# Packing of the first group's pair products into x1: SP move order, a joint-slot move set, and the matching ACT waits

A Trainium2 kernel in raw Bass, reviewed for correctness before it was run.

## The reference

~~~python
import numpy as np
import jax
import jax.numpy as jnp
def _softmax(x, axis=-1):
    return jax.nn.softmax(x, axis=axis)
def _gelu(x):
    return jax.nn.gelu(x, approximate=True)
def _silu(x):
    return jax.nn.silu(x)
def _sigmoid(x):
    return jax.nn.sigmoid(x)
def _layernorm(x, axis=-1, eps=1e-05):
    m = jnp.mean(x, axis=axis, keepdims=True)
    v = jnp.var(x, axis=axis, keepdims=True)
    return (x - m) / jnp.sqrt(v + eps)
def _scatter_add(tgt, idx, src, axis=0):
    return tgt.at[idx].add(src)
def _segment_sum(src, seg, n):
    return jax.ops.segment_sum(src, seg, n)
kernel_name = 'mk_dlrm_tower_d1_rec_r8_579097'
def setup_inputs(seed: int=0):
    np.random.seed(seed)
    _w = jnp.asarray
    def _rec_inputs():
        import jax
        import jax.numpy as jnp
        _tk = jax.random.key(seed)
        ids = jnp.stack([jax.random.randint(jax.random.fold_in(_tk, 200 + f), (2048,), 0, v, jnp.int32) for f, v in enumerate([1250, 12500, 1250, 1250, 125000, 1250, 1000, 1000, 1250, 1000, 12500, 12500, 1000, 1250, 1000, 1000, 1250, 1000, 1000, 1250, 1000, 1000, 12500, 1250, 12500, 12500])], axis=1)
        tbl_0 = 0.05 * jax.random.normal(jax.random.fold_in(_tk, 500 + 0), (1250, 128), jnp.float32)
        tbl_1 = 0.05 * jax.random.normal(jax.random.fold_in(_tk, 500 + 1), (12500, 128), jnp.float32)
        tbl_2 = 0.05 * jax.random.normal(jax.random.fold_in(_tk, 500 + 2), (1250, 128), jnp.float32)
        tbl_3 = 0.05 * jax.random.normal(jax.random.fold_in(_tk, 500 + 3), (1250, 128), jnp.float32)
        tbl_4 = 0.05 * jax.random.normal(jax.random.fold_in(_tk, 500 + 4), (125000, 128), jnp.float32)
        tbl_5 = 0.05 * jax.random.normal(jax.random.fold_in(_tk, 500 + 5), (1250, 128), jnp.float32)
        tbl_6 = 0.05 * jax.random.normal(jax.random.fold_in(_tk, 500 + 6), (1000, 128), jnp.float32)
        tbl_7 = 0.05 * jax.random.normal(jax.random.fold_in(_tk, 500 + 7), (1000, 128), jnp.float32)
        tbl_8 = 0.05 * jax.random.normal(jax.random.fold_in(_tk, 500 + 8), (1250, 128), jnp.float32)
        tbl_9 = 0.05 * jax.random.normal(jax.random.fold_in(_tk, 500 + 9), (1000, 128), jnp.float32)
        tbl_10 = 0.05 * jax.random.normal(jax.random.fold_in(_tk, 500 + 10), (12500, 128), jnp.float32)
        tbl_11 = 0.05 * jax.random.normal(jax.random.fold_in(_tk, 500 + 11), (12500, 128), jnp.float32)
        tbl_12 = 0.05 * jax.random.normal(jax.random.fold_in(_tk, 500 + 12), (1000, 128), jnp.float32)
        tbl_13 = 0.05 * jax.random.normal(jax.random.fold_in(_tk, 500 + 13), (1250, 128), jnp.float32)
        tbl_14 = 0.05 * jax.random.normal(jax.random.fold_in(_tk, 500 + 14), (1000, 128), jnp.float32)
        tbl_15 = 0.05 * jax.random.normal(jax.random.fold_in(_tk, 500 + 15), (1000, 128), jnp.float32)
        tbl_16 = 0.05 * jax.random.normal(jax.random.fold_in(_tk, 500 + 16), (1250, 128), jnp.float32)
        tbl_17 = 0.05 * jax.random.normal(jax.random.fold_in(_tk, 500 + 17), (1000, 128), jnp.float32)
        tbl_18 = 0.05 * jax.random.normal(jax.random.fold_in(_tk, 500 + 18), (1000, 128), jnp.float32)
        tbl_19 = 0.05 * jax.random.normal(jax.random.fold_in(_tk, 500 + 19), (1250, 128), jnp.float32)
        tbl_20 = 0.05 * jax.random.normal(jax.random.fold_in(_tk, 500 + 20), (1000, 128), jnp.float32)
        tbl_21 = 0.05 * jax.random.normal(jax.random.fold_in(_tk, 500 + 21), (1000, 128), jnp.float32)
        tbl_22 = 0.05 * jax.random.normal(jax.random.fold_in(_tk, 500 + 22), (12500, 128), jnp.float32)
        tbl_23 = 0.05 * jax.random.normal(jax.random.fold_in(_tk, 500 + 23), (1250, 128), jnp.float32)
        tbl_24 = 0.05 * jax.random.normal(jax.random.fold_in(_tk, 500 + 24), (12500, 128), jnp.float32)
        tbl_25 = 0.05 * jax.random.normal(jax.random.fold_in(_tk, 500 + 25), (12500, 128), jnp.float32)
        _rk = jax.random.fold_in(_tk, 7)
        r_dense_features = 7.22013e-05 + 1.00017 * jax.random.normal(jax.random.fold_in(_rk, 101), (2048, 128), jnp.float32)
        W_top1 = 0.0456912 * jax.random.normal(jax.random.fold_in(_tk, 801), (479, 512), jnp.float32)
        W_top2 = 0.0441942 * jax.random.normal(jax.random.fold_in(_tk, 802), (512, 256), jnp.float32)
        W_top3 = 0.0625 * jax.random.normal(jax.random.fold_in(_tk, 803), (256, 1), jnp.float32)
        b_top1 = jnp.zeros((512,), jnp.float32)
        b_top2 = jnp.zeros((256,), jnp.float32)
        return (r_dense_features, ids, tbl_0, tbl_1, tbl_2, tbl_3, tbl_4, tbl_5, tbl_6, tbl_7, tbl_8, tbl_9, tbl_10, tbl_11, tbl_12, tbl_13, tbl_14, tbl_15, tbl_16, tbl_17, tbl_18, tbl_19, tbl_20, tbl_21, tbl_22, tbl_23, tbl_24, tbl_25, W_top1, b_top1, W_top2, b_top2, W_top3)
    r_dense_features, ids, tbl_0, tbl_1, tbl_2, tbl_3, tbl_4, tbl_5, tbl_6, tbl_7, tbl_8, tbl_9, tbl_10, tbl_11, tbl_12, tbl_13, tbl_14, tbl_15, tbl_16, tbl_17, tbl_18, tbl_19, tbl_20, tbl_21, tbl_22, tbl_23, tbl_24, tbl_25, W_top1, b_top1, W_top2, b_top2, W_top3 = _rec_inputs()
    def _L0_rec_setup():
        import jax, jax.numpy as jnp
        import numpy as np
        FEATURE_NUM = 27
        key = jax.random.key(seed)
        k1, k2 = jax.random.split(key)
        B, N, D = (8192, FEATURE_NUM - 1, 128)
        dense_features = jax.random.normal(k1, (B, D), dtype=jnp.float32)
        sparse_features = jax.random.normal(k2, (B, N, D), dtype=jnp.float32)
        return {'dense_features': dense_features, 'sparse_features': sparse_features}
    _L0_rec_all = _L0_rec_setup()
    _L0_rec_in = {k: v for k, v in _L0_rec_all.items() if k in ()}
    del _L0_rec_all
    return {'r_dense_features': r_dense_features, 'ids': ids, 'tbl_0': tbl_0, 'tbl_1': tbl_1, 'tbl_2': tbl_2, 'tbl_3': tbl_3, 'tbl_4': tbl_4, 'tbl_5': tbl_5, 'tbl_6': tbl_6, 'tbl_7': tbl_7, 'tbl_8': tbl_8, 'tbl_9': tbl_9, 'tbl_10': tbl_10, 'tbl_11': tbl_11, 'tbl_12': tbl_12, 'tbl_13': tbl_13, 'tbl_14': tbl_14, 'tbl_15': tbl_15, 'tbl_16': tbl_16, 'tbl_17': tbl_17, 'tbl_18': tbl_18, 'tbl_19': tbl_19, 'tbl_20': tbl_20, 'tbl_21': tbl_21, 'tbl_22': tbl_22, 'tbl_23': tbl_23, 'tbl_24': tbl_24, 'tbl_25': tbl_25, 'W_top1': W_top1, 'b_top1': b_top1, 'W_top2': W_top2, 'b_top2': b_top2, 'W_top3': W_top3}
def reference(r_dense_features, ids, tbl_0, tbl_1, tbl_2, tbl_3, tbl_4, tbl_5, tbl_6, tbl_7, tbl_8, tbl_9, tbl_10, tbl_11, tbl_12, tbl_13, tbl_14, tbl_15, tbl_16, tbl_17, tbl_18, tbl_19, tbl_20, tbl_21, tbl_22, tbl_23, tbl_24, tbl_25, W_top1, b_top1, W_top2, b_top2, W_top3):
    import jax
    import jax.numpy as jnp
    def _L0_rec_ref(dense_features, sparse_features):
        import jax, jax.numpy as jnp
        import numpy as np
        FEATURE_NUM = 27
        combined = jnp.concatenate([dense_features[:, None, :], sparse_features], axis=1)
        interactions = jnp.einsum('bfd,bgd->bfg', combined, combined)
        iu, ju = jnp.triu_indices(FEATURE_NUM, k=1)
        return interactions[:, iu, ju]
    e = jnp.stack([tbl_0[ids[:, 0]], tbl_1[ids[:, 1]], tbl_2[ids[:, 2]], tbl_3[ids[:, 3]], tbl_4[ids[:, 4]], tbl_5[ids[:, 5]], tbl_6[ids[:, 6]], tbl_7[ids[:, 7]], tbl_8[ids[:, 8]], tbl_9[ids[:, 9]], tbl_10[ids[:, 10]], tbl_11[ids[:, 11]], tbl_12[ids[:, 12]], tbl_13[ids[:, 13]], tbl_14[ids[:, 14]], tbl_15[ids[:, 15]], tbl_16[ids[:, 16]], tbl_17[ids[:, 17]], tbl_18[ids[:, 18]], tbl_19[ids[:, 19]], tbl_20[ids[:, 20]], tbl_21[ids[:, 21]], tbl_22[ids[:, 22]], tbl_23[ids[:, 23]], tbl_24[ids[:, 24]], tbl_25[ids[:, 25]]], axis=1)
    z = _L0_rec_ref(r_dense_features, e)
    z = z.reshape(z.shape[0], -1)
    h = jnp.concatenate([z, r_dense_features], axis=1)
    h = jnp.maximum(h @ W_top1 + b_top1, 0.0)
    h = jnp.maximum(h @ W_top2 + b_top2, 0.0)
    y = h @ W_top3
    return y
_drawn_inputs = setup_inputs
def setup_inputs(seed=0):
    import zlib
    import numpy as np
    out = dict(_drawn_inputs(seed))
    spreads = {'b_top1': (0.0, 0.1), 'b_top2': (0.0, 0.1)}
    factors = {}
    for name, (base, spread) in spreads.items():
        noise = np.random.default_rng([zlib.crc32(name.encode()), seed]).standard_normal(out[name].shape)
        drawn = base * np.exp(spread * noise) if base else spread * noise
        out[name] = jnp.asarray(drawn.astype(out[name].dtype))
    for name, factor in factors.items():
        out[name] = (out[name] * factor).astype(out[name].dtype)
    return out
~~~

## The kernel before

This version passed the check below.

~~~python
import concourse.bass as bass
from concourse import mybir
from contextlib import ExitStack
BATCH = 2048
DIM = 128
TABLE_ROWS = [1250, 12500, 1250, 1250, 125000, 1250, 1000, 1000, 1250, 1000, 12500, 12500, 1000,
              1250, 1000, 1000, 1250, 1000, 1000, 1250, 1000, 1000, 12500, 1250, 12500, 12500]
N_TABLES = len(TABLE_ROWS)
FEATURES = N_TABLES + 1
HIDDEN1 = 512
HIDDEN2 = 256
TILE = 128
N_TILES = BATCH // TILE
SLOTS = 2
GROUPS = N_TILES // SLOTS
GCOLS = SLOTS * TILE
N_ONEHOT = 7
N_EXTRA = 2
SMALL = min(TABLE_ROWS)
SMALL_TABLES = [f for f in range(N_TABLES) if TABLE_ROWS[f] == SMALL]
ONEHOT_TABLES, EXTRA_TABLES = SMALL_TABLES[:N_ONEHOT], SMALL_TABLES[N_ONEHOT:N_ONEHOT + N_EXTRA]
GATHERED_TABLES = [f for f in range(N_TABLES) if f not in ONEHOT_TABLES + EXTRA_TABLES] + EXTRA_TABLES
N_GATHERED = len(GATHERED_TABLES)
TABLE_ORDER = GATHERED_TABLES + ONEHOT_TABLES
SPLIT = N_GATHERED + 1
OH_ROWS = 8
OH_PARTS = SMALL // OH_ROWS
OH_PER_BANK = 512 // GCOLS
PER_BANK = 512 // TILE
T_BATCHES = -(-SPLIT // PER_BANK)
assert T_BATCHES == -(-(SPLIT - N_EXTRA) // PER_BANK)
ONEHOT_BUFS = 3
BANK_BATCHES = [(T_BATCHES + 1) // 2, T_BATCHES // 2]
ROWS = 32
PACK = 128 // ROWS
GMM = TILE // PACK
CHUNK = 8
CHUNKS = GMM // CHUNK
PAIR_G = FEATURES - 1
PAIRS = FEATURES * (FEATURES - 1) // 2
PAIR_KT = -(-PAIRS // 128)
PAIR_ROWS = PAIRS // PAIR_KT
BLOCK_KT = -(-PAIR_G // PACK)
KT1 = PAIR_KT + 1
M1 = HIDDEN1 // 128
M2 = HIDDEN2 // 128
UNIT = OH_ROWS * DIM
W1_UNITS = KT1 * HIDDEN1 // UNIT
UNITS = N_EXTRA + N_ONEHOT + W1_UNITS + M1 * HIDDEN2 // UNIT
STAGES = PAIR_G * GCOLS // UNIT
def pair_moves():
    moves, left = [], list(range(PAIR_G))
    for kt in range(PAIR_KT):
        row = 0
        for f in list(left):
            if row + PAIR_G - f <= PAIR_ROWS:
                moves.append((f, kt, row))
                row += PAIR_G - f
                left.remove(f)
        assert row == PAIR_ROWS
    return moves
MOVES = pair_moves()
def w1_rows():
    unused = [0] * (128 - PAIR_ROWS)
    rows = []
    for kt in range(PAIR_KT):
        for f, tile, _ in MOVES:
            if tile == kt:
                rows += [pair_row(f, g) for g in range(f, PAIR_G)]
        rows += unused
    return rows + list(range(PAIRS, PAIRS + DIM))
def extra(q):
    return N_EXTRA if isinstance(q, int) and q == 0 else 0
def products_before(q):
    return 0 if isinstance(q, int) and q == 0 else N_ONEHOT * q + N_EXTRA
def product_banks(q):
    return -(-(N_ONEHOT + extra(q)) // OH_PER_BANK)
def product_banks_before(q):
    return 0 if isinstance(q, int) and q == 0 else product_banks(1) * (q - 1) + product_banks(0)
def batches_after(q, i):
    return [k for k in range(T_BATCHES) if max(0, N_ONEHOT + extra(q) - 1 - T_BATCHES + k) == i]
def pair_row(f, g):
    place = [0] + [t + 1 for t in TABLE_ORDER]
    i, j = sorted((place[f], place[g + 1]))
    return i * (2 * FEATURES - i - 1) // 2 + j - i - 1
def build(nc, dense, dense_t, ids, tables, w1, w1_blocks, b1, w2, b2, w3, out):
    fp32 = mybir.dt.float32
    fp32r = mybir.dt.float32r
    i32 = mybir.dt.int32
    ALU = mybir.AluOpType
    ACT = mybir.ActivationFunctionType
    dense_v = dense.rearrange("(p t) d -> p t d", t=N_TILES)
    ids_v = ids.rearrange("(p t) f -> p (t f)", t=N_TILES)
    out_v = out.rearrange("(p t) o -> p (t o)", t=N_TILES)
    ctx = ExitStack()
    with ctx:
        def sb(name, shape, dt=fp32):
            return ctx.enter_context(nc.sbuf_tensor(name, shape, dt))
        def pb(name, shape):
            return ctx.enter_context(nc.psum_tensor(name, shape, fp32))
        def sem(name):
            return ctx.enter_context(nc.semaphore(name))
        ids_all = sb("ids_all", [128, N_TILES * N_TABLES], i32)
        ids_tile = sb("ids_tile", [128, SLOTS, N_GATHERED], i32)
        ids_cast = sb("ids_cast", [128, SLOTS, N_EXTRA + N_ONEHOT], fp32r)
        emb = sb("emb", [128, SLOTS, N_GATHERED, DIM])
        dns = sb("dns", [128, SLOTS, DIM])
        featT = sb("featT", [128, SLOTS, TILE, ROWS])
        gram_all = sb("gram", [128, PAIR_G * GCOLS])
        gram = gram_all[0:PAIR_G, :].rearrange("f (g n) -> f g n", g=PAIR_G)
        stage = gram_all[:, 0:STAGES * UNIT].rearrange("p (i n) -> p i n", i=STAGES)
        table_high = sb("table_high", [OH_PARTS, N_ONEHOT, OH_ROWS * DIM], fp32r)
        table_low = sb("table_low", [OH_PARTS, N_ONEHOT, OH_ROWS * DIM], fp32r)
        row_id_int = sb("row_id_int", [128, OH_ROWS], i32)
        row_id = sb("row_id", [128, OH_ROWS])
        x1 = sb("x1", [128, KT1, GCOLS])
        x1_high = sb("x1_high", [128, KT1, GCOLS], fp32r)
        x1_low = sb("x1_low", [128, KT1, GCOLS], fp32r)
        h1 = sb("h1", [128, 2, GCOLS])
        h2 = h1
        h1_high = sb("h1_high", [128, M1, GCOLS], fp32r)
        h1_low = sb("h1_low", [128, M1, GCOLS], fp32r)
        y = sb("y", [128, N_TILES])
        w1_high = sb("w1_high", [128, KT1, HIDDEN1], fp32r)
        w1_low = sb("w1_low", [128, KT1, HIDDEN1], fp32r)
        w2_high = sb("w2_high", [128, M1, HIDDEN2], fp32r)
        w2_low = sb("w2_low", [128, M1, HIDDEN2], fp32r)
        w3_sb = sb("w3_sb", [128, M2])
        b1_sb = sb("b1_sb", [128, M1])
        b2_sb = sb("b2_sb", [128, M2])
        ident = sb("ident", [128, 128])
        ident_r = sb("ident_r", [128, 128], fp32r)
        with nc.sbuf_tensor("onehot", [128, ONEHOT_BUFS, OH_ROWS, GCOLS], fp32r) as onehot:
            pass
        w1_quads = sb("w1_quads", [128, BLOCK_KT, HIDDEN1])
        blocks = emb[:, 0, 0:BLOCK_KT * SLOTS, :].rearrange("p (k b) n -> p k (b n)", b=SLOTS)
        ps_t = [pb(f"ps_t{i}", [128, PER_BANK * TILE]) for i in range(2)]
        ps_g = [pb(f"ps_g{i}", [128, CHUNK, 128]) for i in range(2)]
        ps_y = ps_t[T_BATCHES % 2]
        ps_m = [pb(f"ps_m{i}", [128, 512]) for i in range(2)]
        ids_loaded = sem("ids_loaded")
        ids_copied = sem("ids_copied")
        pool_passed = sem("pool_passed")
        sp_passed = sem("sp_passed")
        gathered = [sem(f"gathered{b}") for b in range(SLOTS)]
        dense_loaded = [sem(f"dense_loaded{b}") for b in range(SLOTS)]
        biases_loaded = sem("biases_loaded")
        ident_ready = sem("ident_ready")
        pads_zeroed = sem("pads_zeroed")
        row_ids_made = sem("row_ids_made")
        setup_done = sem("setup_done")
        unit_loaded = [sem(f"unit_loaded{i}") for i in range(UNITS)]
        unit_high = sem("unit_high")
        unit_low = sem("unit_low")
        ids_casted = sem("ids_casted")
        ids_spread = sem("ids_spread")
        onehot_made = sem("onehot_made")
        onehot_used = sem("onehot_used")
        transposed = sem("transposed")
        bank_copied = [sem(f"bank_copied{i}") for i in range(2)]
        products_copied = sem("products_copied")
        gram_made = sem("gram_made")
        gram_copied = sem("gram_copied")
        blocks_copied = sem("blocks_copied")
        blocks_weights_loaded = sem("blocks_weights_loaded")
        x1_packed = [sem(f"x1_packed{b}") for b in range(SLOTS)]
        x1_high_made = sem("x1_high_made")
        x1_low_made = sem("x1_low_made")
        h1_made = sem("h1_made")
        h1_copied = sem("h1_copied")
        h1_low_made = sem("h1_low_made")
        h2_made = sem("h2_made")
        h2_copied = sem("h2_copied")
        y_made = sem("y_made")
        y_copied = sem("y_copied")
        out_stored = sem("out_stored")
        def features(f, n):
            return featT[:, :, :, f:f + n].rearrange("d b s f -> d f b s")
        def onehot_rows(i, n):
            per_buffer = CHUNK * 128 // GCOLS
            at = i % per_buffer * GCOLS
            return ps_g[i // per_buffer % 2][:, :, :].rearrange("p k n -> p (k n)")[:, at:at + n * GCOLS]
        def transposed_batch(q, b, i):
            bank = i % 2
            k = min(PER_BANK, SPLIT - extra(q) - i * PER_BANK)
            src = ps_t[bank][:, 0:k * TILE].rearrange("d (f s) -> d f s", f=k)
            return bank, src, features(i * PER_BANK, k)[:, :, b, :]
        x1_tiles = [(PAIR_ROWS, 0, PAIR_KT), (128, PAIR_KT, KT1)]
        w1_half = KT1 // W1_UNITS
        def table_parts(n):
            if n >= N_EXTRA:
                return table_high[:, n - N_EXTRA, :], table_low[:, n - N_EXTRA, :]
            room = ((x1_high, x1_low), (h1_high, h1_low))[n]
            return tuple(part[0:OH_PARTS, :, :].rearrange("p k n -> p (k n)") for part in room)
        def unit(u):
            if u < N_EXTRA + N_ONEHOT:
                src = tables[(EXTRA_TABLES + ONEHOT_TABLES)[u]].rearrange("(p k) d -> p k d", k=OH_ROWS)
                return (src,) + table_parts(u)
            if u < UNITS - 1:
                k = (u - N_EXTRA - N_ONEHOT) * w1_half
                src = w1.rearrange("(k p) n -> p k n", p=128)[:, k:k + w1_half, :]
                return src, w1_high[:, k:k + w1_half, :], w1_low[:, k:k + w1_half, :]
            return w2.rearrange("(k p) n -> p k n", p=128), w2_high[:, :, :], w2_low[:, :, :]
        def staged(u, like):
            room = stage[0:like.shape[0], u % STAGES, :]
            return room if len(like.shape) == 2 else room.rearrange("p (k n) -> p k n", k=like.shape[1])
        def block_move(n, s, j):
            k = len(range(j, PAIR_G, PACK))
            buf = ps_g[n % 2][s * ROWS:(s + 1) * ROWS, :, s * PAIR_G + j:s * PAIR_G + j + (k - 1) * PACK + 1:PACK]
            first = n * CHUNK * PACK + s
            dst = blocks[j * ROWS:(j + 1) * ROWS, 0:k, first:first + (CHUNK - 1) * PACK + 1:PACK]
            return dst, buf.rearrange("f m k -> f k m")
        block = ctx.enter_context(nc.Block())
        @block.sync
        def _(sp):
            def load_dense(t, b):
                sp.dma_start(dns[:, b, :], dense_v[:, bass.ds(t, 1), :]).then_inc(dense_loaded[b], 16)
            def dense_to_x1(q, b, first=False):
                if not first:
                    sp.wait_ge(x1_high_made, SLOTS * (q - 1) + b + 1)
                    sp.sem_inc(sp_passed)
                    sp.wait_ge(x1_low_made, SLOTS * (q - 1) + b + 1)
                    sp.sem_inc(sp_passed)
                sp.dma_start(x1[:, PAIR_KT, b * TILE:(b + 1) * TILE], dense_t[:, bass.ds(q * GCOLS + b * TILE, TILE)])\
                    .then_inc(x1_packed[b], 16)
            def pack_x1(q, b, first=False):
                dense_to_x1(q, b, first)
                cols = slice(b * TILE, (b + 1) * TILE)
                sp.wait_ge(gram_copied, CHUNKS * (SLOTS * q + b + 1))
                sp.sem_inc(sp_passed)
                for f, kt, row in MOVES:
                    sp.dma_start(x1[row:row + PAIR_G - f, kt, cols], gram[f:f + 1, f:PAIR_G, cols])\
                        .then_inc(x1_packed[b], 16)
            def next_dense(q, b):
                sp.wait_ge(transposed, T_BATCHES * (SLOTS * q + b + 1))
                sp.sem_inc(sp_passed)
                load_dense(SLOTS * (q + 1) + b, b)
            def load_unit(u):
                src, high, _ = unit(u)
                sp.dma_start(staged(u, src), src).then_inc(unit_loaded[u], 16)
            sp.dma_start(ids_all[:, :], ids_v).then_inc(ids_loaded, 16)
            for b in range(SLOTS):
                load_dense(b, b)
            for u in range(UNITS):
                if u >= STAGES:
                    sp.wait_ge(unit_high, u - STAGES + 1)
                    sp.wait_ge(unit_low, u - STAGES + 1)
                load_unit(u)
            for b in range(SLOTS):
                next_dense(0, b)
                pack_x1(0, b, first=True)
            with sp.Fori(1, GROUPS - 1) as q:
                for b in range(SLOTS):
                    next_dense(q, b)
                    pack_x1(q, b)
            for b in range(SLOTS):
                dense_to_x1(GROUPS - 1, b)
            sp.wait_ge(y_copied, GROUPS)
            sp.dma_start(out_v, y[:, :]).then_inc(out_stored, 16)
            sp.wait_ge(out_stored, 16)
        @block.gpsimd
        def _(pool):
            pool.memset(ident[:, :], 0.0).then_inc(ident_ready, 1)
            pool.wait_ge(ident_ready, 1)
            pool.affine_select(out=ident[:, :], in_=ident[:, :], compare_op=ALU.not_equal, fill=1.0,
                               base=0, pattern=[[-1, 128]], channel_multiplier=1).then_inc(ident_ready, 1)
            pool.iota(row_id_int[:, :], pattern=[[1, OH_ROWS]], base=0, channel_multiplier=OH_ROWS).then_inc(row_ids_made, 1)
            def gather(q, b, first=False):
                t = SLOTS * q + b
                if not first:
                    pool.wait_ge(transposed, T_BATCHES * (t - SLOTS + 1))
                    pool.sem_inc(pool_passed)
                pool.tensor_copy(ids_tile[:, b, :], ids_all[:, bass.ds(t * N_TABLES, N_GATHERED)]).then_inc(ids_copied, 1)
                pool.wait_ge(ids_copied, t + 1)
                pool.sem_inc(pool_passed)
                for f in range(N_GATHERED - extra(q)):
                    pool.indirect_dma_start(
                        out=emb[:, b, f, :], out_offset=None, in_=tables[GATHERED_TABLES[f]][:, :],
                        in_offset=bass.IndirectOffsetOnAxis(ap=ids_tile[:, b, f:f + 1], axis=0),
                    ).then_inc(gathered[b], 16)
            pool.wait_ge(ids_loaded, 16)
            for b in range(SLOTS):
                gather(0, b, first=True)
            with pool.Fori(1, GROUPS) as q:
                for b in range(SLOTS):
                    gather(q, b)
        @block.tensor
        def _(pe):
            def spread_ids(q, i):
                n = N_EXTRA - extra(q) + i
                for b in range(SLOTS):
                    last = nc.tensor.matmul(ps_m[i % 2][:, b * TILE:(b + 1) * TILE],
                                            ids_cast[:, b, n:n + 1].to_broadcast([128, 128]), ident_r[:, :],
                                            start=True, stop=True)
                last.then_inc(ids_spread, 1)
            def spread_third_ids(q):
                pe.wait_ge(onehot_made, products_before(q) + 1)
                spread_ids(q, 2)
            def onehot_product(q, i, first=False):
                pe.wait_ge(onehot_made, products_before(q) + i + 1)
                if first:
                    pe.wait_ge(unit_high, i + 1)
                    pe.wait_ge(unit_low, i + 1)
                    if i >= 2 * CHUNK * 128 // GCOLS:
                        pe.wait_ge(products_copied, (i - 2 * CHUNK * 128 // GCOLS) // OH_PER_BANK + 1)
                elif i in (0, CHUNK * 128 // GCOLS):
                    pe.wait_ge(gram_copied, SLOTS * CHUNKS * q - (1 if i == 0 else 0))
                high, low = table_parts(N_EXTRA - extra(q) + i)
                for r in range(OH_ROWS):
                    for part in (high, low):
                        last = nc.tensor.matmul(
                            onehot_rows(i, 1), part[:, r * DIM:(r + 1) * DIM],
                            onehot[0:OH_PARTS, i % ONEHOT_BUFS, r, :], start=(r == 0 and part is high),
                            stop=(r == OH_ROWS - 1 and part is low))
                last.then_inc(onehot_used, 1)
                if i + 3 < N_ONEHOT + extra(q):
                    pe.wait_ge(onehot_made, products_before(q) + i + 2)
                    spread_ids(q, i + 3)
            def transpose_batch(q, b, i):
                if i == 0:
                    pe.wait_ge(gathered[b], 16 * (N_GATHERED * (q + 1) - N_EXTRA))
                    pe.wait_ge(dense_loaded[b], 16 * (q + 1))
                uses = (SLOTS * q + b) * BANK_BATCHES[i % 2] + i // 2
                if not (isinstance(q, int) and uses == 0):
                    pe.wait_ge(bank_copied[i % 2], uses)
                for k in range(min(PER_BANK, SPLIT - extra(q) - i * PER_BANK)):
                    f = i * PER_BANK + k
                    src = dns[:, b, :] if f == 0 else emb[:, b, f - 1, :]
                    last = nc.tensor.transpose(ps_t[i % 2][:, k * TILE:(k + 1) * TILE], src, ident[:, :])
                last.then_inc(transposed, 1)
            def products_and_transposes(q, first=False):
                for i in range(N_ONEHOT + extra(q)):
                    onehot_product(q, i, first)
                    for k in batches_after(q, i):
                        transpose_batch(q, 0, k)
            def features_ready(q, b):
                for bank in range(2):
                    pe.wait_ge(bank_copied[bank], (SLOTS * q + b + 1) * BANK_BATCHES[bank])
                if b == 0:
                    pe.wait_ge(products_copied, product_banks_before(q) + product_banks(q))
            def gram_chunk(q, b, c, first=False, final=False):
                n = b * CHUNKS + c
                if not (first and n < 2):
                    pe.wait_ge(gram_copied, SLOTS * CHUNKS * q + n - 1)
                if final and n >= 2:
                    pe.wait_ge(blocks_copied, n - 1)
                for k in range(CHUNK):
                    s = (c * CHUNK + k) * PACK
                    last = nc.tensor.matmul(ps_g[n % 2][:, k, 0:PACK * PAIR_G], featT[:, b, s:s + PACK, :],
                                            featT[:, b, s:s + PACK, 1:FEATURES], start=True, stop=True)
                last.then_inc(gram_made, 1)
            def split_products(out, w_high, w_low, x_high, x_low, first, final):
                nc.tensor.matmul(out, w_high, x_high, start=first, stop=False)
                nc.tensor.matmul(out, w_high, x_low, start=False, stop=False)
                return nc.tensor.matmul(out, w_low, x_high, start=False, stop=final)
            def layer1(q, m):
                if m >= 2:
                    pe.wait_ge(h1_copied, M1 * q + m - 1)
                for kt in range(KT1):
                    n = PAIR_ROWS if kt < PAIR_KT else 128
                    cols = slice(m * 128, (m + 1) * 128)
                    last = split_products(ps_m[m % 2][:, 0:GCOLS], w1_high[0:n, kt, cols], w1_low[0:n, kt, cols],
                                          x1_high[0:n, kt, :], x1_low[0:n, kt, :], kt == 0, kt == KT1 - 1)
                last.then_inc(h1_made, 1)
            def layer1_blocks(m):
                if m >= 2:
                    pe.wait_ge(h1_copied, M1 * (GROUPS - 1) + m - 1)
                cols = slice(m * 128, (m + 1) * 128)
                out = ps_m[m % 2][:, 0:GCOLS]
                split_products(out, w1_high[:, PAIR_KT, cols], w1_low[:, PAIR_KT, cols],
                               x1_high[:, PAIR_KT, :], x1_low[:, PAIR_KT, :], True, False)
                for kt in range(BLOCK_KT):
                    n = min(PACK, PAIR_G - kt * PACK) * ROWS
                    last = nc.tensor.matmul(out, w1_quads[0:n, kt, cols], blocks[0:n, kt, :], start=False,
                                            stop=(kt == BLOCK_KT - 1))
                last.then_inc(h1_made, 1)
            def layer2(q):
                def products(m, kts):
                    for kt in kts:
                        cols = slice(m * 128, (m + 1) * 128)
                        last = split_products(ps_m[m][:, 0:GCOLS], w2_high[:, kt, cols], w2_low[:, kt, cols],
                                              h1_high[:, kt, :], h1_low[:, kt, :], kt == 0, kt == M1 - 1)
                    return last
                pe.wait_ge(h1_low_made, M1 * (q + 1) - 1)
                products(0, range(M1 - 1))
                pe.wait_ge(h1_copied, M1 * (q + 1))
                products(1, range(M1 - 1))
                pe.wait_ge(h1_low_made, M1 * (q + 1))
                for m in range(M2):
                    products(m, [M1 - 1]).then_inc(h2_made, 1)
            def layer3(q, tiles):
                pe.wait_ge(bank_copied[T_BATCHES % 2], tiles * BANK_BATCHES[T_BATCHES % 2])
                pe.wait_ge(h2_copied, M2 * (q + 1))
                for b in range(SLOTS):
                    for kt in range(M2):
                        last = nc.tensor.matmul(ps_y[:, b:b + 1], h2[:, kt, b * TILE:(b + 1) * TILE],
                                                w3_sb[:, kt:kt + 1], start=(kt == 0), stop=(kt == M2 - 1))
                last.then_inc(y_made, 1)
            pe.wait_ge(ident_ready, 2)
            pe.wait_ge(setup_done, 3)
            def first_layer_and_transposes(q, scores=True):
                if scores:
                    pe.wait_ge(y_copied, q - 1)
                for i in range(2):
                    transpose_batch(q, 1, i)
                pe.wait_ge(x1_high_made, SLOTS * q)
                pe.wait_ge(x1_low_made, SLOTS * q)
                for m in range(M1):
                    layer1(q - 1, m)
                    if 2 + m < T_BATCHES:
                        transpose_batch(q, 1, 2 + m)
            def group(q, mlp=True, scores=True):
                first = isinstance(q, int) and q == 0
                products_and_transposes(q, first)
                if scores:
                    layer3(q - 2, SLOTS * q + 1)
                features_ready(q, 0)
                for c in range(CHUNKS):
                    gram_chunk(q, 0, c, first)
                if mlp:
                    first_layer_and_transposes(q, scores)
                    layer2(q - 1)
                else:
                    for i in range(T_BATCHES):
                        transpose_batch(q, 1, i)
                features_ready(q, 1)
                for c in range(CHUNKS):
                    gram_chunk(q, 1, c)
                    if c == 0:
                        if mlp:
                            pe.wait_ge(h2_copied, M2 * q)
                        pe.wait_ge(ids_casted, q + 2)
                        for i in range(2):
                            spread_ids(q + 1, i)
                    if c == 2:
                        spread_third_ids(q + 1)
            pe.wait_ge(ids_casted, 1)
            for i in range(2):
                spread_ids(0, i)
            spread_third_ids(0)
            group(0, mlp=False, scores=False)
            pe.wait_ge(unit_high, UNITS)
            pe.wait_ge(unit_low, UNITS)
            group(1, scores=False)
            with pe.Fori(2, GROUPS - 1) as q:
                group(q)
            q = GROUPS - 1
            products_and_transposes(q)
            layer3(q - 2, SLOTS * q + 1)
            features_ready(q, 0)
            for c in range(CHUNKS):
                gram_chunk(q, 0, c, final=True)
            first_layer_and_transposes(q)
            features_ready(q, 1)
            for c in range(CHUNKS):
                gram_chunk(q, 1, c, final=True)
            layer2(q - 1)
            pe.wait_ge(x1_high_made, SLOTS * q + 1)
            pe.wait_ge(x1_low_made, SLOTS * q + 1)
            pe.wait_ge(blocks_weights_loaded, 16)
            pe.wait_ge(gram_copied, N_TILES * CHUNKS)
            pe.wait_ge(blocks_copied, SLOTS * CHUNKS)
            for m in range(M1):
                if m < M2:
                    pe.wait_ge(h2_copied, M2 * (q - 1) + m + 1)
                layer1_blocks(m)
                if m == 0:
                    layer3(q - 1, N_TILES)
            layer2(q)
            pe.wait_ge(y_copied, q)
            layer3(q, N_TILES)
        @block.vector
        def _(dve):
            def cast_ids(q):
                src = ids_all[:, bass.ds(q * SLOTS * N_TABLES, SLOTS * N_TABLES)].rearrange("p (b f) -> p b f", b=SLOTS)
                nc.vector.tensor_copy(ids_cast[:, :, :], src[:, :, N_GATHERED - N_EXTRA:N_TABLES]).then_inc(ids_casted, 1)
            def make_onehot(q, i):
                dve.wait_ge(ids_spread, products_before(q) + i + 1)
                if i >= ONEHOT_BUFS:
                    dve.wait_ge(onehot_used, products_before(q) + i - ONEHOT_BUFS + 1)
                elif not (isinstance(q, int) and q == 0):
                    n = N_ONEHOT + (extra(q - 1) if isinstance(q, int) else 0)
                    last = (n - 1 - i) // ONEHOT_BUFS * ONEHOT_BUFS + i
                    before = products_before(q - 1)
                    dve.wait_ge(onehot_used, before + last + 1)
                nc.vector.tensor_tensor(
                    onehot[:, i % ONEHOT_BUFS, :, :],
                    ps_m[i % 2][:, 0:GCOLS].unsqueeze(1).to_broadcast([128, OH_ROWS, GCOLS]),
                    row_id[:, :].unsqueeze(2).to_broadcast([128, OH_ROWS, GCOLS]), ALU.is_equal).then_inc(onehot_made, 1)
            def copy_transposes(q, i):
                bank, src, dst = transposed_batch(q, 1, i)
                dve.wait_ge(transposed, T_BATCHES * (SLOTS * q + 1) + i + 1)
                nc.vector.tensor_copy(dst, src).then_inc(bank_copied[bank], 1)
            def copy_blocks(n):
                dve.wait_ge(gram_made, SLOTS * CHUNKS * (GROUPS - 1) + n + 1)
                for s in range(PACK // 2, PACK):
                    for j in range(PACK):
                        dst, src = block_move(n, s, j)
                        last = nc.vector.tensor_copy(dst, src)
                last.then_inc(blocks_copied, 1)
            def split_x1(q, b):
                dve.wait_ge(x1_high_made, SLOTS * q + b + 1)
                for p, k0, k1 in x1_tiles:
                    at = (slice(0, p), slice(k0, k1), slice(b * TILE, (b + 1) * TILE))
                    last = nc.vector.tensor_sub(x1_low[at], x1[at], x1_high[at].bitcast(fp32))
                last.then_inc(x1_low_made, 1)
            def split_h1(q, m):
                dve.wait_ge(h1_copied, M1 * q + m + 1)
                nc.vector.tensor_sub(h1_low[:, m, :], h1[:, m % 2, :],
                                     h1_high[:, m, :].bitcast(fp32)).then_inc(h1_low_made, 1)
            def first_layer_and_transposes(q, mlp=True):
                for i in range(2):
                    copy_transposes(q, i)
                for m in range(M1):
                    if mlp:
                        split_h1(q - 1, m)
                    if 2 + m < T_BATCHES:
                        copy_transposes(q, 2 + m)
            def group(q, mlp=True):
                if mlp:
                    for i in range(ONEHOT_BUFS, N_ONEHOT):
                        make_onehot(q, i)
                cast_ids(q + 1)
                if mlp:
                    for b in range(SLOTS):
                        split_x1(q - 1, b)
                first_layer_and_transposes(q, mlp)
                for i in range(ONEHOT_BUFS):
                    make_onehot(q + 1, i)
            nc.vector.memset(featT[:, :, :, FEATURES:ROWS], 0.0).then_inc(setup_done, 1)
            dve.wait_ge(row_ids_made, 1)
            nc.vector.tensor_copy(row_id[:, :], row_id_int[:, :]).then_inc(setup_done, 1)
            dve.wait_ge(ident_ready, 2)
            nc.vector.tensor_copy(ident_r[:, :], ident[:, :]).then_inc(setup_done, 1)
            dve.wait_ge(ids_loaded, 16)
            dve.wait_ge(setup_done, 3)
            cast_ids(0)
            make_onehot(0, 0)
            for u in range(UNITS):
                if u + 1 < N_EXTRA + N_ONEHOT:
                    make_onehot(0, u + 1)
                dve.wait_ge(unit_high, u + 1)
                _, high, low = unit(u)
                nc.vector.tensor_sub(low, staged(u, low), high.bitcast(fp32)).then_inc(unit_low, 1)
            group(0, mlp=False)
            with dve.Fori(1, GROUPS - 1) as q:
                group(q)
            q = GROUPS - 1
            for i in range(ONEHOT_BUFS, N_ONEHOT):
                make_onehot(q, i)
            split_x1(q - 1, 0)
            for c in range(CHUNKS):
                if c == CHUNKS - 1:
                    split_x1(q - 1, 1)
                copy_blocks(c)
            first_layer_and_transposes(q)
            for c in range(CHUNKS):
                copy_blocks(CHUNKS + c)
            dve.wait_ge(x1_high_made, SLOTS * q + 1)
            nc.vector.tensor_sub(x1_low[:, PAIR_KT, :], x1[:, PAIR_KT, :],
                                 x1_high[:, PAIR_KT, :].bitcast(fp32)).then_inc(x1_low_made, 1)
            for m in range(M1):
                split_h1(q, m)
        @block.scalar
        def _(act):
            with nc.allow_non_contiguous_dma(reason="768 bias values, once"):
                act.dma_start(b1_sb[:, :], b1.rearrange("(m p) -> p m", p=128)).then_inc(biases_loaded, 16)
                act.dma_start(b2_sb[:, :], b2.rearrange("(m p) -> p m", p=128)).then_inc(biases_loaded, 16)
                act.dma_start(w3_sb[:, :], w3.rearrange("(m p) o -> p (m o)", p=128)).then_inc(biases_loaded, 16)
            def split_unit(u):
                act.wait_ge(unit_loaded[u], 16)
                _, high, _ = unit(u)
                nc.scalar.activation(high, staged(u, high), ACT.Copy).then_inc(unit_high, 1)
            for u in range(N_EXTRA + N_ONEHOT):
                split_unit(u)
            def copy_product(q, j):
                k = min(OH_PER_BANK, N_ONEHOT + extra(q) - OH_PER_BANK * j)
                act.wait_ge(onehot_used, products_before(q) + OH_PER_BANK * j + k)
                nc.scalar.activation(
                    features(SPLIT - extra(q) + OH_PER_BANK * j, k),
                    onehot_rows(OH_PER_BANK * j, k).rearrange("d (f b s) -> d f b s", f=k, b=SLOTS),
                    ACT.Copy).then_inc(products_copied, 1)
            def copy_transposes(q, i):
                bank, src, dst = transposed_batch(q, 0, i)
                act.wait_ge(transposed, T_BATCHES * SLOTS * q + i + 1)
                nc.scalar.activation(dst, src, ACT.Copy).then_inc(bank_copied[bank], 1)
            def copy_first_half(q):
                for i in range(N_ONEHOT + extra(q)):
                    if isinstance(q, int) and q == 0 and i % 2 == 0 and i // 2 < UNITS - N_EXTRA - N_ONEHOT:
                        split_unit(N_EXTRA + N_ONEHOT + i // 2)
                    if i % OH_PER_BANK == OH_PER_BANK - 1 or i == N_ONEHOT + extra(q) - 1:
                        copy_product(q, i // OH_PER_BANK)
                    for k in batches_after(q, i):
                        copy_transposes(q, k)
            def copy_gram(q, b, c):
                n = b * CHUNKS + c
                act.wait_ge(gram_made, SLOTS * CHUNKS * q + n + 1)
                cols = gram[:, :, b * TILE + c * CHUNK * PACK:b * TILE + (c + 1) * CHUNK * PACK]
                cols = cols.rearrange("f g (k s) -> f s k g", s=PACK)
                for s in range(PACK):
                    last = nc.scalar.activation(
                        cols[:, s, :, :], ps_g[n % 2][s * ROWS:s * ROWS + PAIR_G, :, s * PAIR_G:(s + 1) * PAIR_G],
                        ACT.Copy)
                last.then_inc(gram_copied, 1)
            def copy_blocks(n):
                act.wait_ge(gram_made, SLOTS * CHUNKS * (GROUPS - 1) + n + 1)
                for s in range(PACK // 2):
                    for j in range(PACK):
                        dst, src = block_move(n, s, j)
                        last = nc.scalar.activation(dst, src, ACT.Copy)
                last.then_inc(gram_copied, 1)
            def split_x1(q, b):
                act.wait_ge(x1_packed[b], 16 * (len(MOVES) + 1) * (q + 1))
                for p, k0, k1 in x1_tiles:
                    at = (slice(0, p), slice(k0, k1), slice(b * TILE, (b + 1) * TILE))
                    last = nc.scalar.activation(x1_high[at], x1[at], ACT.Copy)
                last.then_inc(x1_high_made, 1)
            def relu1(q, first=False):
                for m in range(M1):
                    act.wait_ge(h1_made, M1 * q + m + 1)
                    if not (first and m < 2):
                        act.wait_ge(h1_low_made, M1 * q + m - 1)
                    nc.scalar.activation(h1[:, m % 2, :], ps_m[m % 2][:, 0:GCOLS], ACT.Relu, bias=b1_sb[:, m:m + 1])
                    nc.scalar.activation(h1_high[:, m, :], ps_m[m % 2][:, 0:GCOLS], ACT.Relu,
                                         bias=b1_sb[:, m:m + 1]).then_inc(h1_copied, 1)
            def relu2(q):
                for m in range(M2):
                    act.wait_ge(h2_made, M2 * q + m + 1)
                    nc.scalar.activation(h2[:, m, :], ps_m[m % 2][:, 0:GCOLS], ACT.Relu,
                                         bias=b2_sb[:, m:m + 1]).then_inc(h2_copied, 1)
            def copy_scores(q):
                act.wait_ge(y_made, q + 1)
                nc.scalar.activation(y[:, bass.ds(q * SLOTS, SLOTS)], ps_y[:, 0:SLOTS], ACT.Copy).then_inc(y_copied, 1)
            def group(q, mlp=True, scores=True):
                copy_first_half(q)
                if mlp:
                    split_x1(q - 1, 0)
                if scores:
                    copy_scores(q - 2)
                if not mlp:
                    act.wait_ge(unit_low, UNITS)
                for c in range(CHUNKS):
                    if c == CHUNKS - 1 and mlp:
                        split_x1(q - 1, 1)
                    copy_gram(q, 0, c)
                if mlp:
                    relu1(q - 1, first=not scores)
                    relu2(q - 1)
                for c in range(CHUNKS):
                    copy_gram(q, 1, c)
            group(0, mlp=False, scores=False)
            act.wait_ge(biases_loaded, 48)
            group(1, scores=False)
            with act.Fori(2, GROUPS - 1) as q:
                group(q)
            q = GROUPS - 1
            copy_first_half(q)
            split_x1(q - 1, 0)
            copy_scores(q - 2)
            for c in range(CHUNKS):
                if c == CHUNKS - 1:
                    split_x1(q - 1, 1)
                copy_blocks(c)
            act.dma_start(w1_quads[:, :, :], w1_blocks.rearrange("(k p) n -> p k n", p=128))\
                .then_inc(blocks_weights_loaded, 16)
            relu1(q - 1)
            for b in range(SLOTS):
                act.wait_ge(x1_packed[b], 16 * ((len(MOVES) + 1) * q + 1))
            nc.scalar.activation(x1_high[:, PAIR_KT, :], x1[:, PAIR_KT, :], ACT.Copy).then_inc(x1_high_made, 1)
            for c in range(CHUNKS):
                copy_blocks(CHUNKS + c)
            relu2(q - 1)
            copy_scores(q - 1)
            relu1(q)
            relu2(q)
            copy_scores(q)
def kernel(**inputs):
    import numpy as _np
    import concourse.bacc as _bacc
    from concourse import mybir as _mybir
    from concourse.bass_utils import run_bass_kernel_spmd as _run
    nc = _bacc.Bacc("TRN2", target_bir_lowering=False, num_devices=1)
    by_tile = _np.asarray(inputs["r_dense_features"]).reshape(TILE, N_TILES, DIM).transpose(2, 1, 0)
    inputs["dense_t"] = by_tile.reshape(DIM, BATCH)
    names = ["r_dense_features", "dense_t", "ids"] + [f"tbl_{f}" for f in range(N_TABLES)]
    names += ["W_top1", "b_top1", "W_top2", "b_top2", "W_top3"]
    arrays, args = {}, {}
    for name in names:
        a = inputs[name]
        if name == "ids":
            a = a[:, TABLE_ORDER]
        if name == "W_top1":
            rows = _np.zeros((BLOCK_KT * PACK, ROWS, HIDDEN1), a.dtype)
            for g in range(PAIR_G):
                rows[g, 0:g + 1] = a[[pair_row(f, g) for f in range(g + 1)]]
            blocks = rows.reshape(BLOCK_KT * 128, HIDDEN1)
            arrays["in_w1_blocks_dram"] = blocks
            args["w1_blocks"] = nc.dram_tensor("in_w1_blocks_dram", blocks.shape, _mybir.dt.from_np(blocks.dtype),
                                               kind="ExternalInput").ap()
            a = a[w1_rows()]
        a = _np.ascontiguousarray(a)
        arrays[f"in_{name}_dram"] = a
        args[name] = nc.dram_tensor(f"in_{name}_dram", a.shape, _mybir.dt.from_np(a.dtype), kind="ExternalInput").ap()
    out = nc.dram_tensor("out_0_dram", (BATCH, 1), _mybir.dt.float32, kind="ExternalOutput").ap()
    build(nc, args["r_dense_features"], args["dense_t"], args["ids"], [args[f"tbl_{f}"] for f in range(N_TABLES)], args["W_top1"],
          args["w1_blocks"], args["b_top1"], args["W_top2"], args["b_top2"], args["W_top3"], out)
    r = _run(nc, [arrays], core_ids=[0])
    return r.results[0]["out_0_dram"]
~~~

## The change

The change cuts the number of DMAs that SP must issue between the first group's Gram copies and its first layer. In group 0 the first 18 row moves still run once per slot. The remaining 8 wait until both slots' Gram columns exist and then move 256 columns at once under a new semaphore, `both_packed`. ACT's waits on `x1_packed` are rebased, because group 0 now adds fewer increments to it than later groups do.

~~~diff
--- before.py
+++ after.py
@@ -59,8 +59,9 @@
                 left.remove(f)
         assert row == PAIR_ROWS
     return moves
 MOVES = pair_moves()
+EARLY_MOVES = 18
 def w1_rows():
     unused = [0] * (128 - PAIR_ROWS)
     rows = []
     for kt in range(PAIR_KT):
@@ -163,8 +164,9 @@
         gram_copied = sem("gram_copied")
         blocks_copied = sem("blocks_copied")
         blocks_weights_loaded = sem("blocks_weights_loaded")
         x1_packed = [sem(f"x1_packed{b}") for b in range(SLOTS)]
+        both_packed = sem("both_packed")
         x1_high_made = sem("x1_high_made")
         x1_low_made = sem("x1_low_made")
         h1_made = sem("h1_made")
         h1_copied = sem("h1_copied")
@@ -222,16 +224,27 @@
                     sp.wait_ge(x1_low_made, SLOTS * (q - 1) + b + 1)
                     sp.sem_inc(sp_passed)
                 sp.dma_start(x1[:, PAIR_KT, b * TILE:(b + 1) * TILE], dense_t[:, bass.ds(q * GCOLS + b * TILE, TILE)])\
                     .then_inc(x1_packed[b], 16)
-            def pack_x1(q, b, first=False):
-                dense_to_x1(q, b, first)
-                cols = slice(b * TILE, (b + 1) * TILE)
+            def gram_ready(q, b):
                 sp.wait_ge(gram_copied, CHUNKS * (SLOTS * q + b + 1))
                 sp.sem_inc(sp_passed)
-                for f, kt, row in MOVES:
-                    sp.dma_start(x1[row:row + PAIR_G - f, kt, cols], gram[f:f + 1, f:PAIR_G, cols])\
-                        .then_inc(x1_packed[b], 16)
+            def move_pairs(moves, cols, moved):
+                for f, kt, row in moves:
+                    sp.dma_start(x1[row:row + PAIR_G - f, kt, cols], gram[f:f + 1, f:PAIR_G, cols]).then_inc(moved, 16)
+            def pack_x1(q, b):
+                dense_to_x1(q, b)
+                gram_ready(q, b)
+                move_pairs(MOVES, slice(b * TILE, (b + 1) * TILE), x1_packed[b])
+            def pack_first_x1():
+                dense_to_x1(0, 0, first=True)
+                gram_ready(0, 0)
+                move_pairs(MOVES[:EARLY_MOVES], slice(0, TILE), x1_packed[0])
+                next_dense(0, 1)
+                gram_ready(0, 1)
+                move_pairs(MOVES[EARLY_MOVES:], slice(0, GCOLS), both_packed)
+                dense_to_x1(0, 1, first=True)
+                move_pairs(MOVES[:EARLY_MOVES], slice(TILE, GCOLS), x1_packed[1])
             def next_dense(q, b):
                 sp.wait_ge(transposed, T_BATCHES * (SLOTS * q + b + 1))
                 sp.sem_inc(sp_passed)
                 load_dense(SLOTS * (q + 1) + b, b)
@@ -245,11 +258,10 @@
                 if u >= STAGES:
                     sp.wait_ge(unit_high, u - STAGES + 1)
                     sp.wait_ge(unit_low, u - STAGES + 1)
                 load_unit(u)
-            for b in range(SLOTS):
-                next_dense(0, b)
-                pack_x1(0, b, first=True)
+            next_dense(0, 0)
+            pack_first_x1()
             with sp.Fori(1, GROUPS - 1) as q:
                 for b in range(SLOTS):
                     next_dense(q, b)
                     pack_x1(q, b)
@@ -609,9 +621,11 @@
                         dst, src = block_move(n, s, j)
                         last = nc.scalar.activation(dst, src, ACT.Copy)
                 last.then_inc(gram_copied, 1)
             def split_x1(q, b):
-                act.wait_ge(x1_packed[b], 16 * (len(MOVES) + 1) * (q + 1))
+                if isinstance(q, int) and q == 0 and b == 0:
+                    act.wait_ge(both_packed, 16 * (len(MOVES) - EARLY_MOVES))
+                act.wait_ge(x1_packed[b], 16 * ((len(MOVES) + 1) * q + EARLY_MOVES + 1))
                 for p, k0, k1 in x1_tiles:
                     at = (slice(0, p), slice(k0, k1), slice(b * TILE, (b + 1) * TILE))
                     last = nc.scalar.activation(x1_high[at], x1[at], ACT.Copy)
                 last.then_inc(x1_high_made, 1)
@@ -664,9 +678,9 @@
             act.dma_start(w1_quads[:, :, :], w1_blocks.rearrange("(k p) n -> p k n", p=128))\
                 .then_inc(blocks_weights_loaded, 16)
             relu1(q - 1)
             for b in range(SLOTS):
-                act.wait_ge(x1_packed[b], 16 * ((len(MOVES) + 1) * q + 1))
+                act.wait_ge(x1_packed[b], 16 * ((len(MOVES) + 1) * (q - 1) + EARLY_MOVES + 2))
             nc.scalar.activation(x1_high[:, PAIR_KT, :], x1[:, PAIR_KT, :], ACT.Copy).then_inc(x1_high_made, 1)
             for c in range(CHUNKS):
                 copy_blocks(CHUNKS + c)
             relu2(q - 1)
~~~

## The check

The check is the build for the chip, then a run in the instruction-level simulator with its race detector on. The run must end, and the outputs must be finite and agree with the reference within bounds. The ways it can end:

A. it passes
B. a data race: two accesses to the same memory (SBUF, PSUM or DRAM) that nothing orders, a PSUM bank conflict among them
C. a semaphore race: a wait that different increments can meet, or an increment or clear that is not ordered with a wait and can change what the wait sees
D. deadlock or hang: instructions wait on each other for ever, whether the build finds the cycle, the simulator stops, or the run times out
E. NaN or inf turns up in an output or on the way
F. wrong values: finite, but they differ from the reference by more than the check allows
G. a read of memory that was never written or still holds another tile's data, or an access out of bounds
H. the build refuses the kernel: no space, an operand or instruction that the hardware rules do not allow, or a check of the builder such as low-precision accumulation
I. the chip stops the program with an error

## The review, before the run

**Counts on `x1_packed[b]`.** `len(MOVES)` is 26.
- Group 0 gives each slot one dense DMA and 18 moves, so 19 completions of 16.
- `pack_x1` in `sp.Fori(1, GROUPS - 1)` runs for q = 1..6 and adds 27 per trip.
- `split_x1(q, b)` waits for `16 * ((len(MOVES) + 1) * q + EARLY_MOVES + 1)`, which is 19, 46, ..., 181 units. That equals 19 + 27q for q = 0..6.
- The last group adds only a dense DMA, giving 182. The final wait is `27 * 6 + 18 + 2 = 182`.

Every wait asks for the exact running total.

**Can a later increment meet an earlier wait?** No. `dense_to_x1(1, b)` first waits for `x1_high_made` and `x1_low_made` to reach b + 1. ACT raises `x1_high_made` only after its own `x1_packed[b]` wait. The same guard holds on every trip and for the final dense load.

**`both_packed`.** Eight DMAs add 128 and one wait asks for `16 * (26 - 18)` = 128. The branch `isinstance(q, int) and q == 0 and b == 0` is taken, because `group(1, scores=False)` passes the integer 0. Inside `act.Fori` q is not an int, and the later integer call has q = 6. `split_x1(0, 1)` needs no second wait because ACT runs in order after slot 0's wait.

**Coverage of x1.** `pair_moves` gives kt 0 five moves (f = 0, 1, 2, 3, 7), kt 1 seven (4, 5, 6, 8, 9, 10, 23) and kt 2 fourteen.
- `MOVES[:18]` therefore fills kt 0, kt 1 and rows 0–74 of kt 2.
- `MOVES[18:]` is f = 17..22, 24, 25 and fills rows 75–116 over columns 0:256.

The two sets neither overlap nor leave a gap, so `x1[0:117, 0:3]` is fully written for both slots. The dense tile is written by the two `dense_to_x1` calls.

**Gram read after write.** The joint moves follow `gram_ready(0, 1)`, which waits for `gram_copied` at 8. That covers both slots' chunks.

**Gram overwritten while being read.** This place deserves the least trust, since the joint moves still read slot 0 columns late. `copy_gram(1, 0, c)` comes after `split_x1(0, 0)` in ACT's program, and that call now waits for `both_packed`. `copy_gram(1, 1, c)` comes after `split_x1(0, 1)`, which waits for slot 1's early moves. Without the `both_packed` wait at b = 0 this would race; with it, it is closed.

**x1 overwritten.** Group 1's moves into slot 0 follow `x1_high_made >= 1` and `x1_low_made >= 1`, so they come after ACT's `both_packed` wait and after both readers. DVE reads x1 only after `x1_high_made`, which carries ACT's waits along.

**Deadlock.** ACT's slot 0 split now depends on slot 1's Gram copies and on `next_dense(0, 1)`. The Gram copies are in ACT's own `group(0)`, already behind it. `next_dense(0, 1)` needs `transposed >= 12` from PE's group 0 (T_BATCHES is 6 with 20 gathered features plus dense: ceil(20/4) = 5 if extras were removed, and the code asserts the two counts agree). Neither depends on SP's moves, so there is no cycle. `next_dense` is defined below `pack_first_x1` but is resolved at call time.

**dns reuse.** `next_dense(0, 1)` keeps its wait on `transposed` before overwriting slot 1.

**Shapes.** The joint move is `[1, n, 256]` to `[n, 256]`; the accepted form was `[1, n, 128]` to `[n, 128]`. The source run is now contiguous across g. The destination still takes its partitions from its leading dimension. A builder objection is a small residual risk.

**Resources and numerics.** One semaphore is added to a few dozen. No SBUF or PSUM is added. The arithmetic and the rows of W1 are unchanged.

Chances: A 93%, B 2%, C 1%, D 1%, E 0.5%, F 1%, G 0.5%, H 1%, I 0%.

Forecast: A.

## The result

The version passed the check.

## An earlier try

An earlier version of this change failed with a semaphore race:

~~~text
SemaphoreRace: Activation (I-2564) waits for semaphore $140 x1_packed1 >= 128, which can be met by SP (I-108) (incremented it to 16), SP (I-109) (incremented it to 32), SP (I-110) (incremented it to 48), SP (I-111) (incremented it to 64), SP (I-112) (incremented it to 80), SP (I-113) (incremented it to 96), SP (I-114) (incremented it to 112), SP (I-115) (incremented it to 128) and also by SP (I-126) (incremented it to 304), SP (I-127) (incremented it to 320), SP (I-128) (incremented it to 336), SP (I-129) (incremented it to 352), SP (I-130) (incremented it to 368), SP (I-131) (incremented it to 384), SP (I-132) (incremented it to 400), SP (I-133) (incremented it to 416): on hardware the wait may pass after either.
~~~

From that version to this one:

~~~diff
--- before.py
+++ after.py
@@ -165,6 +165,7 @@
         blocks_copied = sem("blocks_copied")
         blocks_weights_loaded = sem("blocks_weights_loaded")
         x1_packed = [sem(f"x1_packed{b}") for b in range(SLOTS)]
+        both_packed = sem("both_packed")
         x1_high_made = sem("x1_high_made")
         x1_low_made = sem("x1_low_made")
         h1_made = sem("h1_made")
@@ -227,23 +228,22 @@
             def gram_ready(q, b):
                 sp.wait_ge(gram_copied, CHUNKS * (SLOTS * q + b + 1))
                 sp.sem_inc(sp_passed)
-            def move_pairs(moves, cols, b):
+            def move_pairs(moves, cols, moved):
                 for f, kt, row in moves:
-                    sp.dma_start(x1[row:row + PAIR_G - f, kt, cols], gram[f:f + 1, f:PAIR_G, cols])\
-                        .then_inc(x1_packed[b], 16)
+                    sp.dma_start(x1[row:row + PAIR_G - f, kt, cols], gram[f:f + 1, f:PAIR_G, cols]).then_inc(moved, 16)
             def pack_x1(q, b):
                 dense_to_x1(q, b)
                 gram_ready(q, b)
-                move_pairs(MOVES, slice(b * TILE, (b + 1) * TILE), b)
+                move_pairs(MOVES, slice(b * TILE, (b + 1) * TILE), x1_packed[b])
             def pack_first_x1():
                 dense_to_x1(0, 0, first=True)
                 gram_ready(0, 0)
-                move_pairs(MOVES[:EARLY_MOVES], slice(0, TILE), 0)
+                move_pairs(MOVES[:EARLY_MOVES], slice(0, TILE), x1_packed[0])
                 next_dense(0, 1)
                 gram_ready(0, 1)
-                move_pairs(MOVES[EARLY_MOVES:], slice(0, GCOLS), 1)
+                move_pairs(MOVES[EARLY_MOVES:], slice(0, GCOLS), both_packed)
                 dense_to_x1(0, 1, first=True)
-                move_pairs(MOVES[:EARLY_MOVES], slice(TILE, GCOLS), 1)
+                move_pairs(MOVES[:EARLY_MOVES], slice(TILE, GCOLS), x1_packed[1])
             def next_dense(q, b):
                 sp.wait_ge(transposed, T_BATCHES * (SLOTS * q + b + 1))
                 sp.sem_inc(sp_passed)
@@ -623,9 +623,8 @@
                 last.then_inc(gram_copied, 1)
             def split_x1(q, b):
                 if isinstance(q, int) and q == 0 and b == 0:
-                    act.wait_ge(x1_packed[1], 16 * len(MOVES[EARLY_MOVES:]))
-                late = len(MOVES[EARLY_MOVES:]) if b == 0 else 0
-                act.wait_ge(x1_packed[b], 16 * ((len(MOVES) + 1) * (q + 1) - late))
+                    act.wait_ge(both_packed, 16 * (len(MOVES) - EARLY_MOVES))
+                act.wait_ge(x1_packed[b], 16 * ((len(MOVES) + 1) * q + EARLY_MOVES + 1))
                 for p, k0, k1 in x1_tiles:
                     at = (slice(0, p), slice(k0, k1), slice(b * TILE, (b + 1) * TILE))
                     last = nc.scalar.activation(x1_high[at], x1[at], ACT.Copy)
@@ -680,8 +679,7 @@
                 .then_inc(blocks_weights_loaded, 16)
             relu1(q - 1)
             for b in range(SLOTS):
-                late = len(MOVES[EARLY_MOVES:]) if b == 0 else 0
-                act.wait_ge(x1_packed[b], 16 * ((len(MOVES) + 1) * q + 1 - late))
+                act.wait_ge(x1_packed[b], 16 * ((len(MOVES) + 1) * (q - 1) + EARLY_MOVES + 2))
             nc.scalar.activation(x1_high[:, PAIR_KT, :], x1[:, PAIR_KT, :], ACT.Copy).then_inc(x1_high_made, 1)
             for c in range(CHUNKS):
                 copy_blocks(CHUNKS + c)
~~~

## Which parts matter

Each of these was run through the same check:

- the change without its part at lines 613 to 613 (from `act.wait_ge(x1_packed[b], 16 * (len(MOVES) + 1) * (q + 1))`) of the kernel before: deadlocked ("DeadlockException: Deadlock detected! / simulate(): machine quiescent with 54 timeline(s) still parked — deadlock: /   core 0 I-1060: parked on DeviceAcquire { device: Engine { engine: PE, component: WAIT_STAGE }, role: OTHER, parts: DeviceParts { mask: 65535, mode: 0 } }")
- the change without its part at lines 668 to 668 (from `act.wait_ge(x1_packed[b], 16 * ((len(MOVES) + 1) * q + 1))`) of the kernel before: deadlocked ("DeadlockException: Deadlock detected! / simulate(): machine quiescent with 17 timeline(s) still parked — deadlock: /   core 0 I-2000: parked on SemWait { wait: SyncWait { sync_type: semaphore, id: 136, ant_name: Some("gram_copied"), wait_mode: sem_ge_imm, wait_value: Some(61), wait_reg: None }, receive_overhead_ns: 12 }")

## Why

**Exact totals on `x1_packed`.** Group 0 now adds 19 completions of 16 per slot: one dense load and `MOVES[:EARLY_MOVES]`. Each of the six trips q = 1..6 adds 27, and the last group adds one dense load. `split_x1` waits for `16 * ((len(MOVES) + 1) * q + EARLY_MOVES + 1)`, which is 19 + 27q completions. The final wait is 27·6 + 18 + 2 = 182, which is 181 + 1.

Both runs with a part left out bear on these numbers.
- With the old `split_x1` wait, ACT's first call asks for 432 on slot 0, where group 0 delivers 304. In SP's code the next increment is in `dense_to_x1(1, 0)`, behind `x1_high_made` >= 1. In ACT's code that increment is made after the unmet wait. Each waits for the other, and the run deadlocked.
- With the old final wait, ACT asks for 27·7 + 1 = 190 completions, and 182 ever come. In ACT's code `copy_blocks(CHUNKS + c)` stands after that wait, so `gram_copied` stays at 56 + 4 = 60. The printed wait for 61 fits only PE's `gram_chunk(7, 1, 2)`, where 56 + 6 − 1 = 61. PE waits there for a copy that ACT never reaches.

**A semaphore of its own for the joint moves.** The earlier try put the eight joint moves on `x1_packed[1]` and let ACT wait for 128 there. SP then issued the dense load and 18 further moves on the same semaphore, with no wait on ACT between them. The detector named moves that raise it to 304 through 416 as other ways to meet that wait. Slot 0's split could therefore start while joint moves were still in flight.

Now only those eight DMAs touch `both_packed`. Its one wait, `16 * (len(MOVES) - EARLY_MOVES)` = 128, is the full total. The next increment of `x1_packed[b]` after each total is held back by `sp.wait_ge(x1_high_made, SLOTS * (q - 1) + b + 1)`.

**Gram buffer reuse.** The joint moves read slot 0's Gram columns late, after `gram_ready(0, 1)`. In ACT's code `copy_gram(1, 0, c)` follows `split_x1(0, 0)`, which first waits for `both_packed`. Slot 1's columns are rewritten after `split_x1(0, 1)`, which waits for slot 1's early moves. Placing the `both_packed` wait only at b = 1 would let the first three `copy_gram(1, 0, c)` calls overwrite columns that the joint moves may still read (not run).

**Coverage of x1.** The row tiles hold 5, 7 and 14 moves. The first 18 fill tiles 0 and 1 and rows 0–74 of tile 2. The other eight fill rows 75–116 over both slots, since their columns are `slice(0, GCOLS)`. DVE reads x1 after `x1_high_made`, so it inherits ACT's waits.

**Progress.** SP reaches the joint moves after `next_dense(0, 1)`, which needs `transposed` >= 10, and after `gram_copied` >= 8. PE and ACT produce both within their group 0 code, before ACT's first `split_x1`.

**Not settled.** The first left-out part holds both the `both_packed` wait and the rebased number. Its deadlock follows from the number, so no run isolates the `both_packed` wait. No time was measured, so whether the new order is faster is open.

## On a chip

Nothing shown ran on a chip. The Trainium skill's page "DMA: Bandwidth & Descriptors" says that a hardware-generated DMA on fewer than 16 engines raises its semaphore by the remainder at once, and that only the full count means the data has landed. By the code, every wait on `x1_packed` and `both_packed` asks for the full total in flight, so these waits should hold there too; the gain in time is left open.

## The review in hindsight

The forecast was right. The deciding step was to compare each wait on `x1_packed` with the running total, and then to ask "Can a later increment meet an earlier wait?" The earlier try failed on exactly that question, and the two left-out parts failed on the totals. The review also named the late Gram reads as the place of least trust and closed them through the `both_packed` wait at b = 0.

One step is wrong in its numbers: "`next_dense(0, 1)` needs `transposed >= 12` from PE's group 0 (T_BATCHES is 6 with 20 gathered features plus dense". Ten tables have 1000 rows, of which seven are one-hot and two are extra, so `N_GATHERED` is 19 and `SPLIT` is 20. `T_BATCHES` is therefore 5 and the wait is for 10. The conclusion stands, because PE's group 0 makes all ten transpose batches without needing SP's moves.

## What to carry to other kernels

When a set of DMAs is split or merged, recount every later wait on its semaphore, the ones after the loop included; here a stale number in either of two places deadlocked the run. A wait for part of what is in flight on one semaphore can be met by the wrong DMAs, even when they are issued later. Give such a subset its own semaphore, or hold the later DMAs behind the waiter, and wait for the exact total.
